# A change to a kernel

A Trainium2 kernel in Tile for eight cores. Each change is traced through the code before it is run; then its result is given, and at the end why.

## The inputs

From the reference program:

~~~python
kernel_name = 'mk_prb_d1_jaxref_r8_f93990'
~~~

The reference program's inputs, by name, type and shape, before any split over the cores:

~~~text
L0_attn_x: bfloat16 [4, 512, 128]
L0_attn_wq_lin: bfloat16 [128, 128]
L0_attn_bq_lin: bfloat16 [128]
L0_attn_wk_lin: bfloat16 [128, 128]
L0_attn_bk_lin: bfloat16 [128]
L0_attn_wv_lin: bfloat16 [128, 128]
L0_attn_bv_lin: bfloat16 [128]
L0_attn_wq_loc: bfloat16 [128, 128]
L0_attn_bq_loc: bfloat16 [128]
L0_attn_wk_loc: bfloat16 [128, 128]
L0_attn_bk_loc: bfloat16 [128]
L0_attn_wv_loc: bfloat16 [128, 128]
L0_attn_bv_loc: bfloat16 [128]
L0_attn_wo: bfloat16 [128, 128]
L0_attn_bo: bfloat16 [128]
L0_attn_wg1: bfloat16 [384, 128]
L0_attn_bg1: bfloat16 [128]
L0_attn_wg2: bfloat16 [128, 128]
L0_attn_bg2: bfloat16 [128]
L0_attn_rel_bias: bfloat16 [129, 16]
L0_attn_ln_g: bfloat16 [128]
L0_attn_ln_b: bfloat16 [128]
L0_ffn_ln_g: bfloat16 [128]
L0_ffn_ln_b: bfloat16 [128]
L0_ffn_abel_w: bfloat16 [128, 128]
L0_ffn_abel_b: bfloat16 [128]
L0_ffn_gate_w_moe: bfloat16 [128, 8]
L0_ffn_gate_b_moe: bfloat16 [8]
L0_ffn_w1: bfloat16 [8, 128, 512]
L0_ffn_b1: bfloat16 [8, 512]
L0_ffn_w2: bfloat16 [8, 512, 128]
L0_ffn_b2: bfloat16 [8, 128]
L0_ffn_gens: bfloat16 [3, 128, 128]
L0_ffn_mix_w: bfloat16 [256, 1]
L0_ffn_mix_b: bfloat16 [1]
~~~

## The kernel

This version passes the check below.

~~~python
import numpy as np
import ml_dtypes
import concourse.bass as bass
from concourse import mybir
from concourse.replica_groups import PhysicalAddress, get_dma_mask_from_physical, logical_to_physical_core_id
BF = mybir.dt.bfloat16
F32 = mybir.dt.float32
AF = mybir.ActivationFunctionType
OP = mybir.AluOpType
EPS = 1e-5
NEG = -1.0e30
NSQ = 4
DEN_LO, DEN_HI = 1e-25, 1e30
R8 = [list(range(8))]
def input_shard_spec():
    return {"L0_attn_x": (("core_a", "core_b"), None, None)}
def _consts():
    c = np.zeros((128, 256), np.float32)
    c[:, 0:128] = np.eye(128)
    c[:, 128:256] = np.eye(128)[::-1]
    d = np.zeros((128, 264), np.float32)
    d[:, 0:128] = 2.0 * np.eye(128)
    d[:, 128:256] = 0.5 * np.eye(128)
    d[:, 256:264] = 1.0
    d[0:32, 256] = 0.0
    d[96:128, 263] = 0.0
    return c.astype(ml_dtypes.bfloat16), d.astype(ml_dtypes.bfloat16)
def _consts32():
    c = np.zeros((128, 164), np.float32)
    c[:, 0:128] = np.eye(128)
    c[:, 128:144] = np.tile(np.arange(8), 2)[None, :]
    for i in range(4):
        c[:, 144 + i] = ((np.arange(128) // 8) % 4 == i) * 8.0 ** -0.5
    for i in range(16):
        c[8 * i:8 * i + 8, 148 + i] = 8.0 ** -0.5
    return c
def kernel(tc, ins, outs):
    nc = tc.nc
    A = {k[len("L0_attn_"):]: v for k, v in ins.items() if k.startswith("L0_attn_")}
    F = {k[len("L0_ffn_"):]: v for k, v in ins.items() if k.startswith("L0_ffn_")}
    out = outs[0]
    c_a, c_b = _consts()
    cba_d = nc.inline_tensor(c_a, "cba")
    cbb_d = nc.inline_tensor(c_b, "cbb")
    c32_d = nc.inline_tensor(_consts32(), "c32")
    neg_d = nc.inline_tensor(np.full((16, 126), NEG, np.float32).astype(ml_dtypes.bfloat16), "negs")
    V, S, G, PE = nc.vector, nc.scalar, nc.gpsimd, nc.tensor
    mm = PE.matmul
    pid_v = V.partition_id()
    own_v = pid_v % 2
    with (
        tc.sbuf_pool(name="sb", bufs=1) as sb,
        tc.tile_pool(name="dr", bufs=1, space=bass.MemoryType.DRAM) as dr,
        tc.psum_pool(name="pb", bufs=2) as pb,
        tc.psum_pool(name="pa", bufs=2) as pa,
        tc.psum_pool(name="pf", bufs=1) as pf,
        tc.psum_pool(name="px", bufs=1) as px,
    ):
        T = lambda shape, dt, name: sb.tile(shape, dt, name=name)
        big = lambda: pb.tile([128, 1024], F32, name="big")
        sml = lambda: pa.tile([128, 512], F32, name="sml")
        smlb = lambda: pa.tile([128, 512], BF, name="sml")
        ffb = lambda: pf.tile([128, 512], F32, name="ffb")
        ffbb = lambda: pf.tile([128, 512], BF, name="ffb")
        xpb = lambda: px.tile([128, 512], F32, name="xpb")
        xpbb = lambda: px.tile([128, 512], BF, name="xpb")
        S.preload_act_table_set("natural_log_exp_and_others")
        x_sb = T([128, 4, 128], BF, "x_sb")
        xr = A["x"][0].rearrange("(a p t) d -> p a t d", a=2, t=2)
        nc.sync.dma_start(out=x_sb[:, 0:2], in_=xr[:, 0])
        nc.scalar.dma_start(out=x_sb[:, 2:4], in_=xr[:, 1])
        tzd = dr.tile([16, 192], BF, name="tzd")
        rb = A["rel_bias"][:, :]
        nc.scalar.dma_start(out=tzd[:, 63:128], in_=bass.AP(rb.tensor, rb.offset + 96 * 16, [[1, 16], [-16, 65]]))
        tz_ap = tzd[:]
        nc.gpsimd.dma_start(out=bass.AP(tz_ap.tensor, tz_ap.offset, [[192, 16], [128, 2], [1, 63]]),
                            in_=neg_d[:, :].rearrange("h (a b) -> h a b", a=2))
        b1z = T([128, 128], BF, "b1z")
        V.memset(b1z[64:128, :], 0.0)
        wz = T([128, 512], BF, "wz")
        V.memset(wz[:], 0.0)
        hT = T([128, 576], BF, "hT")
        V.memset(hT[:, 0:32], 0.0)
        V.memset(hT[:, 544:576], 0.0)
        early = T([128, 2], BF, "early")
        V.memset(early[:, bass.ds(own_v, 1)], 0.0)
        brow = T([128, 4, 128], BF, "brow")
        one1 = T([128, 1], BF, "one1")
        onesf = T([128, 1], F32, "onesf")
        V.memset(onesf[:], 1.0)
        negone = T([128, 1], F32, "negone")
        V.memset(negone[:], -1.0)
        V.memset(one1[:], 1.0)
        V.memset(brow[:], 0.0)
        vcb = T([128, 12], BF, "vcb")
        vc = T([128, 12], F32, "vc")
        col = lambda i: vc[:, i:i + 1]
        bcol = lambda i: vcb[:, i:i + 1]
        LNG, LNB, BQL, BKL, FG, FB, BVL, BG1, BG2 = range(9)
        def vcol(i, v, eng):
            eng.dma_start(out=vcb[:, i:i + 1], in_=v[:].unsqueeze(1))
        def load(ap, shape, name, eng=nc.sync):
            t = T(shape, BF, name)
            eng.dma_start(out=t[:], in_=ap)
            return t
        ci = T([128, 256], BF, "ci")
        nc.sync.dma_start(out=ci[:], in_=cba_d[:, 0:256])
        ident, flip = ci[:, 0:128], ci[:, 128:256]
        vcol(LNG, A["ln_g"], nc.sync)
        vcol(LNB, A["ln_b"], nc.sync)
        wq_l = load(A["wq_loc"][:, :], [128, 128], "wq_l")
        wk_l = load(A["wk_loc"][:, :], [128, 128], "wk_l")
        c32 = T([128, 164], F32, "c32")
        nc.sync.dma_start(out=c32[:], in_=c32_d[:, :])
        ident32 = c32[:, 0:128]
        iota16 = c32[:, 128:144].rearrange("p (t e) -> p t e", t=2)
        vcol(BQL, A["bq_loc"], nc.gpsimd)
        vcol(BKL, A["bk_loc"], nc.gpsimd)
        vcol(FG, F["ln_g"], nc.gpsimd)
        vcol(FB, F["ln_b"], nc.gpsimd)
        nc.gpsimd.dma_start(out=b1z[0:32, :], in_=F["b1"].rearrange("e (c f) -> (e c) f", f=128))
        nc.gpsimd.dma_start(out=b1z[32:64, :], in_=F["b1"].rearrange("e (c f) -> (e c) f", f=128))
        gbb = load(F["gate_b_moe"][:].unsqueeze(0).to_broadcast([128, 8]), [128, 8], "gbb", nc.gpsimd)
        nc.gpsimd.dma_start(out=brow[0:1, 0, :], in_=A["bk_lin"][:].unsqueeze(0))
        nc.gpsimd.dma_start(out=brow[0:1, 2, :], in_=A["bq_lin"][:].unsqueeze(0))
        wv_l = load(A["wv_loc"][:, :], [128, 128], "wv_l")
        wkv = T([128, 256], BF, "wkv")
        nc.sync.dma_start(out=wkv[:, 0:128], in_=A["wk_lin"][:, :])
        gens = T([128, 3, 128], BF, "gens")
        nc.sync.dma_start(out=gens[:], in_=F["gens"].rearrange("g p d -> p g d"))
        cb2 = T([128, 264], BF, "cb2")
        nc.sync.dma_start(out=cb2[:], in_=cbb_d[:, :])
        ident2, identh = cb2[:, 0:128], cb2[:, 128:256]
        nc.sync.dma_start(out=wkv[:, 128:256], in_=A["wv_lin"][:, :])
        bvb = load(A["bv_lin"][:].unsqueeze(0).to_broadcast([128, 128]), [128, 128], "bvb")
        gw = load(F["gate_w_moe"][:, :], [128, 8], "gw")
        wq = load(A["wq_lin"][:, :], [128, 128], "wq")
        w1 = T([128, 8, 512], BF, "w1")
        for e in range(0, 8, 2):
            nc.sync.dma_start(out=w1[:, e:e + 2, :], in_=F["w1"][e:e + 2].rearrange("e p f -> p e f"))
        vcol(BVL, A["bv_loc"], nc.sync)
        vcol(BG1, A["bg1"], nc.sync)
        vcol(BG2, A["bg2"], nc.sync)
        wg1 = T([128, 3, 128], BF, "wg1")
        nc.sync.dma_start(out=wg1[:], in_=A["wg1"].rearrange("(c p) d -> p c d", p=128))
        b2 = load(F["b2"][:, :], [8, 128], "b2")
        bob = load(A["bo"][:].unsqueeze(0).to_broadcast([128, 128]), [128, 128], "bob")
        w2 = T([128, 8, 4, 128], BF, "w2")
        for e in range(0, 8, 2):
            nc.sync.dma_start(out=w2[:, e:e + 2, :, :], in_=F["w2"][e:e + 2].rearrange("e (c p) d -> p e c d", p=128))
            if e == 0:
                wg2 = load(A["wg2"][:, :], [128, 128], "wg2")
                wo = load(A["wo"][:, :], [128, 128], "wo")
                aw = load(F["abel_w"][:, :], [128, 128], "aw")
                nc.sync.dma_start(out=brow[0:1, 3, :], in_=F["abel_b"][:].unsqueeze(0))
                mwa = load(F["mix_w"][0:128, :].rearrange("a c -> c a").to_broadcast([128, 128]), [128, 128], "mwa")
                mwc = load(F["mix_w"][128:256, :], [128, 1], "mwc")
                mbb = load(F["mix_b"][:].unsqueeze(0).to_broadcast([128, 1]), [128, 1], "mbb")
        BT = T([128, 16, 64], BF, "BT")
        base_ap = tzd[:]
        nc.scalar.dma_start(out=BT[:], in_=bass.AP(base_ap.tensor, base_ap.offset, [[1, 128], [192, 16], [1, 64]]))
        E_ = mybir.EngineType
        with tc.manual_schedule(engines={E_.PE, E_.DVE, E_.Activation, E_.Pool}):
            def warm(n, N=512):
                for _ in range(n):
                    mm(pwarm[:, 0:N], lhsT=wz[:, 0:128], rhs=wz[:, 0:N], start=True, stop=True)
            pwarm = ffb()
            st = T([128, 4, 6], F32, "st")
            mv = T([128, 4, 4], F32, "mv")
            vv = T([128, 4, 2], F32, "vv")
            xh = T([128, 4, 128], BF, "xh")
            psT = smlb()
            warm(9)
            for u in range(2):
                sl = slice(2 * u, 2 * u + 2)
                for t in (2 * u, 2 * u + 1):
                    V.bn_stats(st[:, t, :], x_sb[:, t, :])
                for t in (2 * u, 2 * u + 1):
                    V.bn_aggr(mv[:, t, 0:2], st[:, t, :])
                V.tensor_scalar(vv[:, sl, 0], mv[:, sl, 1], 1.0 + EPS, EPS * EPS, OP.mult, OP.add)
                V.tensor_scalar(vv[:, sl, 1], mv[:, sl, 1], EPS, None, OP.add)
                S.activation(vv[:, sl, :], vv[:, sl, :], AF.Ln)
                S.activation(mv[:, sl, 2:4], vv[:, sl, :], AF.Exp, scale=-0.5)
            S.copy(vc[:, 0:2], vcb[:, 0:2])
            for u in range(2):
                for t in (2 * u, 2 * u + 1):
                    V.tensor_scalar(xh[:, t, :], x_sb[:, t, :], mv[:, t, 0:1], mv[:, t, 2:3], OP.subtract, OP.mult)
                    PE.transpose(psT[:, t * 128:(t + 1) * 128], xh[:, t, :], ident)
                S.activation(hT[:, 32 + 256 * u:288 + 256 * u].rearrange("d (p t) -> d t p", t=2),
                             psT[:, 256 * u:256 * u + 256].rearrange("d (t p) -> d t p", t=2),
                             AF.Identity, bias=col(LNB), scale=col(LNG))
            mvo = T([128, 2, 4], F32, "mvo")
            V.tensor_copy(mvo[:], mv[:, bass.ds(own_v * 2, 2), :])
            xo = T([128, 2, 128], BF, "xo")
            V.tensor_copy(xo[:], x_sb[:, bass.ds(own_v * 2, 2), :])
            xho = T([128, 2, 128], F32, "xho")
            pso = xpb()
            for t in range(2):
                V.tensor_scalar(xho[:, t, :], xo[:, t, :], mvo[:, t, 0:1], mvo[:, t, 2:3], OP.subtract, OP.mult)
                PE.transpose(pso[:, t * 128:(t + 1) * 128], xho[:, t, :], ident32)
            V.tensor_copy(vc[:, 2:6], vcb[:, 2:6])
            hw = T([128, 320], BF, "hw")
            V.tensor_copy(hw[:], hT[:, bass.ds(own_v * 256, 320)])
            hown = hw[:, 32:288]
            pqq = sml()
            mm(pqq[:, 0:256], lhsT=wq_l[:, :], rhs=hown, start=True, stop=True)
            pk = sml()
            mm(pk[:, 0:320], lhsT=wk_l[:, :], rhs=hw[:, :], start=True, stop=True)
            warm(2)
            qT = T([128, 256], BF, "qT")
            S.activation(qT[:], pqq[:, 0:256], AF.Identity, bias=bcol(BQL))
            xnT32 = T([128, 256], F32, "xnT32")
            V.tensor_scalar(xnT32[:], pso[:, 0:256], col(FG), col(FB), OP.mult, OP.add)
            kT = T([128, 320], BF, "kT")
            V.tensor_scalar(kT[:], pk[:, 0:320], col(BKL), None, OP.add)
            qp = T([128, 4, 256], BF, "qp")
            for i in range(4):
                V.tensor_scalar(qp[:, i, :], qT[:], c32[:, 144 + i:145 + i], None, OP.mult)
            xnT = T([128, 256], BF, "xnT")
            V.tensor_copy(xnT[:], xnT32[:])
            P = T([128, 2, 2, 2, 2, 4, 64], BF, "P")
            scs = {}
            def score_bias(r, jp, first=True):
                if first:
                    scs[r, jp] = big()
                sc = scs[r, jp]
                for jj in range(2):
                    h0 = 4 * (2 * jp + jj) + 2 * r
                    rhs = BT[:, h0:h0 + 2, :].unsqueeze(2).to_broadcast([128, 2, 4, 64])
                    mm(sc[:, jj * 512:(jj + 1) * 512].rearrange("p (a b q) -> p a b q", a=2, b=4), lhsT=flip, rhs=rhs,
                       start=first, stop=True, skip_group_check=True)
            def scores(r, late=False):
                for ii in range(2):
                    for b in range(4):
                        for j in range(4):
                            i = 2 * r + ii
                            c0 = (j % 2) * 512 + ii * 256 + b * 64
                            mm(scs[r, j // 2][:, c0:c0 + 64], lhsT=kT[32 * j:32 * j + 32, 64 * b:64 * b + 128],
                               rhs=qp[32 * j:32 * j + 32, i, 64 * b:64 * b + 64], start=late and j >= 2 and ii == 0 and b == 0, stop=True,
                               skip_group_check=True)
            def exps(r, jp):
                S.activation(P[:, r, jp].rearrange("p j i b q -> p (j i b q)"), scs[r, jp][:], AF.Exp)
            xps = {}
            def xmm(s, XB):
                pp = sml()
                xps[s] = pp
                a, b = pp[:, 0:128], pp[:, 128:256]
                last = s == NSQ
                mm(a, lhsT=B2T[:] if s == 0 else XB[:, 1, :], rhs=U[:] if s == 0 else XB[:, 0, :], start=True, stop=not last)
                if last:
                    mm(a, lhsT=ident, rhs=ident, start=False, stop=True)
                mm(b, lhsT=U[:] if s == 0 else XB[:, 0, :], rhs=B2T[:] if s == 0 else XB[:, 1, :], start=True, stop=not last)
                if last:
                    mm(b, lhsT=ident, rhs=ident, start=False, stop=True)
            def xev(s, XB):
                XN = T([128, 2, 128], BF, f"XB{s + 1}")
                f = lambda t: t[:].rearrange("p a d -> p (a d)")
                V.scalar_tensor_tensor(f(XN), f(XB), 2.0 if s else 1.0, xps[s][:, 0:256], OP.mult, OP.add)
                return XN
            G.memset(brow[32:33, 0:4:2, :], 1.0)
            va = T([128, 4, 129], BF, "va")
            G.memset(va[:, :, 128:129], 1.0)
            sc2 = T([128, 2, 2], F32, "sc2")
            G.tensor_scalar(sc2[:, 0, :], mvo[:, :, 3], 2.0, 1.0, OP.mult, OP.add)
            G.tensor_tensor(sc2[:, 1, :], mvo[:, :, 3], mvo[:, :, 0], OP.mult)
            G.tensor_scalar(sc2[:, 1, :], sc2[:, 1, :], -2.0, None, OP.mult)
            base = T([128, 2, 128], F32, "base")
            for t in range(2):
                G.tensor_scalar(base[:, t, :], xo[:, t, :], sc2[:, 0, t:t + 1], sc2[:, 1, t:t + 1], OP.mult, OP.add)
            mask4 = T([128, 4], BF, "mask4")
            V.tensor_copy(mask4[:], cb2[:, bass.ds(own_v * 4 + 256, 4)])
            gw32 = T([128, 8], F32, "gw32")
            V.tensor_copy(gw32[:], gw[:])
            vl = T([128, 4, 16, 9], BF, "vl")
            V.tensor_copy(vl[:, :, :, 8], mask4[:].unsqueeze(2).to_broadcast([128, 4, 16]))
            G.tensor_copy(vc[:, 6:9], vcb[:, 6:9])
            bg2h = T([128, 1], F32, "bg2h")
            G.tensor_scalar(bg2h[:], col(BG2), 0.5, None, OP.mult)
            woh = T([128, 128], BF, "woh")
            G.tensor_scalar(woh[:], wo[:], 0.5, None, OP.mult)
            mbh = T([128, 1], F32, "mbh")
            G.tensor_scalar(mbh[:], mbb[:], 0.5, None, OP.mult)
            G.tensor_tensor(base[:], base[:], bob[:].unsqueeze(1).to_broadcast([128, 2, 128]), OP.add)
            score_bias(0, 0)
            scs[0, 1] = big()
            scores(0, late=True)
            score_bias(0, 1, first=False)
            exps(0, 0)
            exps(0, 1)
            psv2 = xpb()
            for b in range(4):
                mm(psv2[:, b * 128:(b + 1) * 128], lhsT=hw[:, 64 * b:64 * b + 128], rhs=wv_l[:, :], start=True, stop=True)
            V.tensor_copy(vl[:, :, :, 0:8], psv2[:].rearrange("p (b h d) -> p b h d", b=4, d=8))
            pkk = sml()
            mm(pkk[:].rearrange("p (t a) -> p t a", t=4), lhsT=one1[:, 0:1].to_broadcast([128, 128]), rhs=brow[:, 0:1, :].to_broadcast([128, 4, 128]),
               start=True, stop=True)
            for t in range(4):
                mm(pkk[:, t * 128:(t + 1) * 128], lhsT=hT[:, 32 + t * 128:160 + t * 128], rhs=wkv[:, 0:128], start=False, stop=True,
                   skip_group_check=True)
            pkk4 = pkk[:].rearrange("p (t a) -> p t a", t=4)
            ek = T([128, 4, 128], BF, "ek")
            S.activation(ek[:], pkk4, AF.Exp, bias=negone[:, 0:1])
            pl = ffb()
            for t in range(2):
                mm(pl[:, t * 8:t * 8 + 8], lhsT=xnT32[:, t * 128:(t + 1) * 128], rhs=gw32[:, :], start=True, stop=True)
            lg = T([128, 2, 8], F32, "lg")
            V.tensor_tensor(lg[:], pl[:, 0:16].rearrange("p (t e) -> p t e", t=2), gbb[:].unsqueeze(1).to_broadcast([128, 2, 8]), OP.add)
            mx8 = T([128, 2, 8], F32, "mx8")
            ix8 = T([128, 2, 8], mybir.dt.uint32, "ix8")
            for t in range(2):
                V.max(mx8[:, t, :], lg[:, t, :])
            pp_ = T([128, 2, 2], F32, "pp_")
            V.tensor_tensor(pp_[:, :, 0], mx8[:, :, 0], mx8[:, :, 1], OP.subtract)
            score_bias(1, 0)
            psq = ffb()
            mm(psq[:, 0:256], lhsT=brow[:, 2, :], rhs=one1[:, 0:1].to_broadcast([128, 256]), start=True, stop=False)
            mm(psq[:, 0:256], lhsT=wq[:, :], rhs=hown, start=False, stop=True)
            eq = T([128, 256], BF, "eq")
            S.activation(eq[:], psq[:, 0:256], AF.Exp, bias=negone[:, 0:1])
            pt = T([128, 2], F32, "pt")
            S.activation(pt[:], pp_[:, :, 0], AF.Exp, scale=-1.0)
            score_bias(1, 1)
            scores(1)
            exps(1, 0)
            exps(1, 1)
            pvv = sml()
            for t in range(4):
                mm(pvv[:, t * 128:(t + 1) * 128], lhsT=hT[:, 32 + t * 128:160 + t * 128], rhs=wkv[:, 128:256], start=True, stop=True)
            phk = T([128, 4, 128], BF, "phk")
            V.scalar_tensor_tensor(phk[:], ek[:], 1.0, pkk4, OP.min, OP.max)
            phq = T([128, 256], BF, "phq")
            V.scalar_tensor_tensor(phq[:], eq[:], 1.0, psq[:, 0:256], OP.min, OP.max)
            V.tensor_tensor(va[:, :, 0:128], pvv[:].rearrange("p (t a) -> p t a", t=4), bvb[:].unsqueeze(1).to_broadcast([128, 4, 128]),
                            OP.add)
            moe = T([128, 2, 128], F32, "moe")
            moeb = T([128, 2, 128], BF, "moeb")
            abel = T([128, 2, 128], F32, "abel")
            lab = T([128, 2, 2], F32, "lab")
            jun2 = T([128, 128], F32, "jun2")
            junk = T([128, 1, 2, 128], F32, "junk")
            hid = [T([128, 4, 256], BF, f"hid{e}") for e in range(8)]
            p1s = {}
            pes = {}
            def ffn1(e):
                p1_ = big()
                p1s[e] = p1_
                r0 = 4 * e
                for g in range(2):
                    rows, k = slice(32 * g, 32 * g + 32), r0 + 32 * g + 2 * g
                    mm(p1_[:, 512 * g:512 * g + 256], lhsT=b1z[rows, :], rhs=ident[rows, k:k + 1].to_broadcast([32, 256]),
                       start=True, stop=True)
                for c in range(4):
                    mm(p1_[:, c * 256:(c + 1) * 256], lhsT=w1[:, e, c * 128:(c + 1) * 128], rhs=xnT[:, :], start=(c % 2 == 1),
                       stop=True, skip_group_check=True)
            def gelu(e):
                p4 = p1s[e][:].rearrange("p (a b t) -> p a b t", a=2, b=2)
                S.activation(hid[e][:].rearrange("p (a b) t -> p a b t", b=2)[:, :, 0], p4[:, :, 0], AF.Gelu)
                for c in (1, 3):
                    S.activation(hid[e][:, c], p1s[e][:, c * 256:(c + 1) * 256], AF.Gelu, bias=b1c[:, 4 * e + c:4 * e + c + 1])
            def ffn2(e):
                pe = big() if e == 6 else ffb() if e in (1, 3, 5) else xpb()
                pes[e] = pe
                for t in range(2):
                    for c in range(4):
                        mm(pe[:, t * 128:(t + 1) * 128], lhsT=hid[e][:, c, t * 128:(t + 1) * 128], rhs=w2[:, e, c, :],
                           start=(c == 0), stop=(c == 3))
            def acc(e, ts=(0, 1)):
                for t in ts:
                    V.scalar_tensor_tensor((moeb if e == 5 else moe)[:, t, :], pes[e][:, t * 128:(t + 1) * 128], wd[:, t, e:e + 1], moe[:, t, :],
                                           OP.mult, OP.add)
            pv = xpb()
            pv4 = pv[:, 0:288].rearrange("p (t h e) -> p t h e", t=2, e=9)
            def values(r, jp):
                for j in (2 * jp, 2 * jp + 1):
                    for ii in range(2):
                        h = 4 * j + 2 * r + ii
                        for b in range(4):
                            p0 = 64 * (b % 2)
                            mm(pv4[p0:p0 + 64, b // 2, h, :], lhsT=P[:, r, j // 2, j % 2, ii, b, :], rhs=vl[:, b, h, :],
                               start=True, stop=True)
            psk = sml()
            def lin_kv():
                for t in range(4):
                    mm(psk[:, 0:129], lhsT=phk[:, t, :], rhs=va[:, t, :], start=(t == 0), stop=(t == 3))
            values(0, 0)
            values(0, 1)
            pbc = ffbb()
            PE.transpose(pbc[:, 0:128], b1z[:, :], ident)
            lin_kv()
            b1c = T([128, 32], F32, "b1c")
            V.tensor_copy(b1c[:], pbc[:, 0:32])
            kv = T([128, 129], BF, "kv")
            V.tensor_copy(kv[:], psk[:, 0:129])
            ffn1(0)
            gelu(0)
            XB = T([128, 2, 128], BF, "XB0")
            V.tensor_scalar(XB[:, 0], gens[:, bass.ds(pid_v % 3, 1), :].rearrange("p a d -> p (a d)"), 2.0 ** -NSQ, None, OP.mult)
            for t in range(2):
                V.max_index(ix8[:, t, :], mx8[:, t, :], lg[:, t, :])
            ixf = T([128, 2, 2], F32, "ixf")
            V.tensor_copy(ixf[:], ix8[:, :, 0:2])
            psn = sml()
            psn2 = psn[:, 0:258].rearrange("p (t e) -> p t e", t=2)
            for t in range(2):
                mm(psn2[:, t, :], lhsT=phq[:, t * 128:(t + 1) * 128], rhs=kv[:, :], start=True, stop=True)
            pgt = ffbb()
            PE.transpose(pgt[:, 0:128], XB[:, 0, :], ident)
            rd = T([128, 2], F32, "rd")
            V.tensor_scalar(rd[:], psn2[:, :, 128], 1e-6, None, OP.add)
            V.tensor_copy(XB[:, 1], pgt[:, 0:128])
            V.reciprocal(rd[:], rd[:])
            wd = T([128, 2, 8], F32, "wd")
            wa = T([128, 2, 8], F32, "wa")
            V.tensor_scalar(pp_[:, :, 0], pt[:], 1.0, None, OP.add)
            lin = T([128, 2, 128], BF, "lin")
            V.tensor_tensor(lin[:], psn2[:, :, 0:128], rd[:].unsqueeze(2).to_broadcast([128, 2, 128]), OP.mult)
            V.reciprocal(pp_[:, :, 0], pp_[:, :, 0])
            for k, w_ in ((0, wa), (1, wd)):
                V.tensor_tensor(w_[:], iota16, ixf[:, :, k:k + 1].to_broadcast([128, 2, 8]), OP.is_equal)
            V.tensor_tensor(pp_[:, :, 1], pp_[:, :, 0], pt[:], OP.mult)
            ffn1(1)
            gelu(1)
            values(1, 0)
            values(1, 1)
            pp = ffb()
            mm(pp[:, 0:128], lhsT=XB[:, 1, :], rhs=XB[:, 0, :], start=True, stop=True)
            mm(pp[:, 128:256], lhsT=XB[:, 0, :], rhs=XB[:, 1, :], start=True, stop=True)
            plt = smlb()
            for t in range(2):
                PE.transpose(plt[:, t * 128:(t + 1) * 128], lin[:, t, :], ident)
            for k, w_ in ((0, wa), (1, wd)):
                V.tensor_tensor(w_[:], w_[:], pp_[:, :, k:k + 1].to_broadcast([128, 2, 8]), OP.mult)
            rw = T([128, 2, 16], F32, "rw")
            V.reciprocal(rw[:], pv4[:, :, :, 8])
            V.tensor_tensor(wd[:], wd[:], wa[:], OP.add)
            win = T([128, 2, 16, 8], BF, "win")
            V.tensor_tensor(win[:], pv4[:, :, :, 0:8], rw[:].unsqueeze(3).to_broadcast([128, 2, 16, 8]), OP.mult)
            ffn1(2)
            gelu(2)
            okf = T([128, 2, 16], F32, "okf")
            cnt = T([128, 1], F32, "cnt")
            V.tensor_scalar(okf[:], pv4[:, :, :, 8], DEN_LO, None, OP.is_ge)
            V.scalar_tensor_tensor(okf[:], pv4[:, :, :, 8], DEN_HI, okf[:], OP.is_le, OP.mult, accum_out=cnt[:, 0:1])
            linT = T([128, 256], BF, "linT")
            V.tensor_copy(linT[:], plt[:, 0:256])
            pwt = sml()
            for t in range(2):
                PE.transpose(pwt[0:8, t * 128:(t + 1) * 128], wd[:, t, :], ident32)
            plw = smlb()
            for t in range(2):
                PE.transpose(plw[:, t * 128:(t + 1) * 128], win[:, t].rearrange("p h d -> p (h d)"), ident)
            wdT = T([8, 256], BF, "wdT")
            V.tensor_copy(wdT[:], pwt[0:8, 0:256])
            winT = T([128, 256], BF, "winT")
            V.tensor_scalar(winT[:], plw[:, 0:256], col(BVL), None, OP.add)
            ffn2(0)
            B2T = T([128, 128], BF, "B2T")
            V.tensor_copy(B2T[:], pp[:, 128:256])
            U = T([128, 128], BF, "U")
            u0 = T([128, 128], F32, "u0")
            V.scalar_tensor_tensor(u0[:], pp[:, 0:128], 0.25, XB[:, 0], OP.mult, OP.add)
            ffn1(3)
            gelu(3)
            pb2 = sml()
            for t in range(2):
                mm(pb2[:, t * 128:(t + 1) * 128], lhsT=wdT[:, t * 128:(t + 1) * 128], rhs=b2[:, :], start=True, stop=True)
            mm(pb2[0:1, 256:257], lhsT=cnt[:, 0:1], rhs=onesf[:, 0:1], start=True, stop=True)
            V.scalar_tensor_tensor(U[:], u0[:], 1.0 / 6.0, identh, OP.mult, OP.add)
            V.tensor_copy(moe[:].rearrange("p t d -> p (t d)"), pb2[:, 0:256])
            pg = sml()
            mm(pg[:, 0:256], lhsT=wg1[:, 2, :], rhs=hown, start=True, stop=False)
            mm(pg[:, 0:256], lhsT=wg1[:, 1, :], rhs=winT[:, :], start=False, stop=False)
            mm(pg[:, 0:256], lhsT=wg1[:, 0, :], rhs=linT[:, :], start=False, stop=True)
            badi = T([1, 1], mybir.dt.int32, "badi")
            V.tensor_scalar(badi[:], pb2[0:1, 256:257], 4095.5, None, OP.is_lt)
            g1 = T([128, 256], BF, "g1")
            V.tensor_scalar(g1[:], pg[:, 0:256], col(BG1), 0.0, OP.add, OP.max)
            xmm(0, XB)
            XB = xev(0, XB)
            acc(0)
            ffn1(4)
            gelu(4)
            ffn2(1)
            xmm(1, XB)
            XB = xev(1, XB)
            acc(1)
            dlt = T([128, 256], BF, "dlt")
            V.tensor_tensor(dlt[:], linT[:], winT[:], OP.subtract)
            sm_ = T([128, 256], BF, "sm_")
            V.tensor_tensor(sm_[:], linT[:], winT[:], OP.add)
            pg2 = sml()
            mm(pg2[:, 0:256], lhsT=wg2[:, :], rhs=g1[:, :], start=True, stop=True)
            th = T([128, 256], BF, "th")
            S.activation(th[:], pg2[:, 0:256], AF.Tanh, bias=bg2h[:, 0:1], scale=0.5)
            ffn1(5)
            gelu(5)
            xmm(2, XB)
            XB = xev(2, XB)
            ffn2(2)
            acc(2)
            xmm(3, XB)
            XB = xev(3, XB)
            ffn1(6)
            gelu(6)
            xmm(4, XB)
            XB = xev(4, XB)
            allx = T([128, 8, 256], BF, "allx")
            with tc.collective(replica_groups=R8, shared_outs=[allx[:]], sems=1, stream="rot") as cc:
                (rc0,) = cc.sems
                cc.remote_dma_broadcast_einops(allx[:], XB[:].rearrange("p a d -> p (a d)"), remote_sem=rc0,
                                               repeat="R p f -> S p R f")
                cc.wait_inc(rc0, 16, acquire=[allx[:]])
            V.tensor_tensor(dlt[:], dlt[:], th[:], OP.mult)
            mx = T([128, 256], BF, "mx")
            V.tensor_tensor(mx[:], sm_[:], dlt[:], OP.add)
            ffn2(3)
            acc(3)
            pab = sml()
            mm(pab[:, 0:256].rearrange("p (t d) -> p t d", t=2), lhsT=one1[:, 0:1].to_broadcast([128, 128]), rhs=brow[:, 3:4, :].to_broadcast([128, 2, 128]),
               start=True, stop=True)
            for t in range(2):
                mm(pab[:, t * 128:(t + 1) * 128], lhsT=xnT[:, t * 128:(t + 1) * 128], rhs=aw[:, :], start=False, stop=True,
                   skip_group_check=True)
            ffn1(7)
            S.activation(abel[:].rearrange("p t d -> p (t d)"), pab[:, 0:256], AF.Gelu)
            gelu(7)
            pao = sml()
            for t in range(2):
                mm(pao[:, t * 128:(t + 1) * 128], lhsT=mx[:, t:256:2], rhs=woh[:, :], start=True, stop=True)
            ba = T([128, 2, 128], F32, "ba")
            G.tensor_tensor(ba[:], base[:], abel[:], OP.add)
            ffn2(4)
            base2 = T([128, 2, 128], F32, "base2")
            V.tensor_tensor(base2[:], pao[:, 0:256].rearrange("p (t d) -> p t d", t=2), ba[:], OP.add)
            bad_r = nc.values_load(badi[0:1, 0:1], engines=[E_.PE, E_.DVE, E_.Activation, E_.Pool, E_.SP], min_val=0, max_val=1)
            with tc.If(bad_r > 0):
                fz = T([128, 4], BF, "fz")
                V.tensor_scalar(fz[:], mask4[:], -1.0, -NEG, OP.add, OP.mult)
                qh = T([128, 256], BF, "qh")
                smx, sdn = T([128, 2], F32, "smx"), T([128, 2], F32, "sdn")
                sx, sy, sp = T([128, 2, 128], F32, "sx"), T([128, 2, 128], F32, "sy"), T([128, 2, 128], BF, "sp")
                spT = T([128, 2, 128], BF, "spT")
                bc = lambda t: t[:].unsqueeze(2).to_broadcast([128, 2, 128])
                bth, vlh = T([128, 64], BF, "bth"), T([128, 4, 8], BF, "vlh")
                with tc.For_i(0, 16) as h:
                    V.tensor_scalar(qh[:], qT[:], c32[:, bass.ds(148 + h, 1)], None, OP.mult)
                    V.tensor_copy(bth[:], BT[:, bass.ds(h, 1), :].rearrange("p a q -> p (a q)"))
                    V.tensor_copy(vlh[:], vl[:, :, bass.ds(h, 1), 0:8].rearrange("p b a d -> p b (a d)"))
                    ps_ = sml()
                    for b in range(4):
                        o_ = ps_[64 * (b % 2):64 * (b % 2) + 64, 128 * (b // 2):128 * (b // 2) + 128]
                        mm(o_, lhsT=qh[:, 64 * b:64 * b + 64], rhs=kT[:, 64 * b:64 * b + 128], start=True, stop=False)
                        mm(o_, lhsT=bth[:, :], rhs=flip, start=False, stop=False)
                        mm(o_, lhsT=fz[:, b:b + 1].to_broadcast([128, 64]), rhs=ident, start=False, stop=True)
                    p3 = ps_[:, 0:256].rearrange("p (b k) -> p b k", b=2)
                    V.tensor_reduce(smx[:], p3, axis=mybir.AxisListType.X, op=OP.max)
                    V.tensor_tensor(sx[:], p3, bc(smx), OP.subtract)
                    S.activation(sx[:], sx[:], AF.Tanh, scale=0.5)
                    V.tensor_scalar(sy[:], sx[:], -1.0, 1.0, OP.mult, OP.add)
                    V.reciprocal(sy[:], sy[:])
                    V.scalar_tensor_tensor(sy[:], sx[:], 1.0, sy[:], OP.add, OP.mult)
                    V.tensor_reduce(sdn[:], sy[:], axis=mybir.AxisListType.X, op=OP.add)
                    V.reciprocal(sdn[:], sdn[:])
                    V.tensor_tensor(sp[:], sy[:], bc(sdn), OP.mult)
                    pT_ = smlb()
                    for u in range(2):
                        PE.transpose(pT_[:, 128 * u:128 * u + 128], sp[:, u, :], ident)
                    V.tensor_copy(spT[:].rearrange("p a q -> p (a q)"), pT_[:, 0:256])
                    po_ = sml()
                    for b in range(4):
                        mm(po_[64 * (b % 2):64 * (b % 2) + 64, 8 * (b // 2):8 * (b // 2) + 8], lhsT=spT[:, b // 2, 64 * (b % 2):64 * (b % 2) + 64],
                           rhs=vlh[:, b, :], start=True, stop=True)
                    V.tensor_copy(win[:, :, bass.ds(h, 1), :].rearrange("p t a d -> p t (a d)"), po_[:, 0:16].rearrange("p (t d) -> p t d", t=2))
                pw_ = smlb()
                for t in range(2):
                    PE.transpose(pw_[:, t * 128:(t + 1) * 128], win[:, t].rearrange("p h d -> p (h d)"), ident)
                V.tensor_scalar(winT[:], pw_[:, 0:256], col(BVL), None, OP.add)
                ph_ = sml()
                mm(ph_[:, 0:256], lhsT=wg1[:, 2, :], rhs=hown, start=True, stop=False)
                mm(ph_[:, 0:256], lhsT=wg1[:, 1, :], rhs=winT[:, :], start=False, stop=False)
                mm(ph_[:, 0:256], lhsT=wg1[:, 0, :], rhs=linT[:, :], start=False, stop=True)
                V.tensor_scalar(g1[:], ph_[:, 0:256], col(BG1), 0.0, OP.add, OP.max)
                pi_ = sml()
                mm(pi_[:, 0:256], lhsT=wg2[:, :], rhs=g1[:, :], start=True, stop=True)
                S.activation(th[:], pi_[:, 0:256], AF.Tanh, bias=bg2h[:, 0:1], scale=0.5)
                V.tensor_tensor(dlt[:], linT[:], winT[:], OP.subtract)
                V.tensor_tensor(sm_[:], linT[:], winT[:], OP.add)
                V.tensor_tensor(dlt[:], dlt[:], th[:], OP.mult)
                V.tensor_tensor(mx[:], sm_[:], dlt[:], OP.add)
                pj_ = sml()
                for t in range(2):
                    mm(pj_[:, t * 128:(t + 1) * 128], lhsT=mx[:, t:256:2], rhs=woh[:, :], start=True, stop=True)
                V.tensor_tensor(base2[:], pj_[:, 0:256].rearrange("p (t d) -> p t d", t=2), ba[:], OP.add)
            acc(4)
            G.tensor_tensor(junk[:, 0], abel[:], mwa[:].unsqueeze(1).to_broadcast([128, 2, 128]), OP.mult)
            ffn2(5)
            acc(5)
            pr = big()
            mm(pr[:, 0:128], lhsT=allx[:, 1, 0:128], rhs=allx[:, 0, 128:256], start=True, stop=True)
            mm(pr[:, 128:129], lhsT=allx[:, 2, 128:256], rhs=mwc[:, :], start=True, stop=True)
            e2u = T([128, 129], BF, "e2u")
            G.tensor_copy(e2u[:, 0:128], allx[:, 2, 0:128])
            e01T = T([128, 128], BF, "e01T")
            S.copy(e01T[:], pr[:, 0:128])
            S.copy(e2u[:, 128:129], pr[:, 128:129])
            for t in range(2):
                S.activation(jun2[:], junk[:, 0, t, :], AF.Copy, accum_out=lab[:, 0, t:t + 1])
            G.tensor_scalar(lab[:, 1, :], lab[:, 0, :], 0.5, mbh[:, 0:1], OP.mult, OP.add)
            ffn2(6)
            ys = T([128, 2, 2, 128], BF, "ys")
            for t in range(2):
                S.activation(ys[:, 0, t, :], pes[6][:, t * 128:(t + 1) * 128], AF.Copy, scale=wd[:, t, 6:7])
            ffn2(7)
            pz = sml()
            mm(pz[:, 0:129], lhsT=e01T[:, :], rhs=e2u[:, :], start=True, stop=True)
            rot = T([128, 129], BF, "rot")
            S.copy(rot[:], pz[:, 0:129])
            moeT = T([128, 256], BF, "moeT")
            d_ = T([128, 2, 128], F32, "d_")
            res = T([128, 2, 128], BF, "res")
            gt = T([128, 2], F32, "gt")
            pmts = [ffb(), sml()]
            for t in range(2):
                V.tensor_scalar(ys[:, 1, t, :], pes[7][:, t * 128:(t + 1) * 128], wd[:, t, 7:8], None, OP.mult)
            for t in range(2):
                mm(pmts[t][:, 0:128], lhsT=moeb[:, t, :], rhs=ident, start=True, stop=False)
            for k in range(2):
                for t in range(2):
                    mm(pmts[t][:, 0:128], lhsT=ys[:, k, t, :], rhs=ident, start=False, stop=k == 1)
            S.copy(moeT[:, 0:128], pmts[0][:, 0:128])
            V.tensor_copy(moeT[:, 128:256], pmts[1][:, 0:128])
            pns, pzs = [big(), big()], [pz, xpb()]
            for t in range(2):
                mm(pzs[t][:, 256:257], lhsT=moeT[:, t * 128:(t + 1) * 128], rhs=rot[:, 128:129], start=True, stop=True)
                mm(pns[t][:, 0:128], lhsT=moeT[:, t * 128:(t + 1) * 128], rhs=rot[:, 0:128], start=True, stop=True)
                S.activation(gt[:, t:t + 1], pzs[t][:, 256:257], AF.Tanh, bias=lab[:, 1, t:t + 1], scale=0.5)
                S.activation(gt[:, t:t + 1], gt[:, t:t + 1], AF.Copy, bias=0.5, scale=0.5)
                V.tensor_tensor(d_[:, t, :], pns[t][:, 0:128], abel[:, t, :], OP.subtract)
            for t in range(2):
                V.scalar_tensor_tensor(res[:, t, :], d_[:, t, :], gt[:, t:t + 1], base2[:, t, :], OP.mult, OP.add)
        every = T([128, 8, 256], BF, "every")
        G.memset(every[:], 0.0)
        with tc.collective(replica_groups=R8, shared_outs=[every[:]], sems=1, stream="out") as cc:
            (recv,) = cc.sems
            for arm in tc.SwitchCoreId([mybir.EngineType.Pool], n=128):
                rank = arm.logical % 8
                base_l = arm.logical - rank
                phys = [logical_to_physical_core_id(base_l + r, arm.node_id_4) for r in range(8)]
                masks = [get_dma_mask_from_physical(p, phys[0]) for p in phys]
                dst = PhysicalAddress.from_phys(phys[0], node_id=arm.node_id_4)
                cc.remote_dma(every[:, rank, :], res[:].rearrange("p t d -> p (t d)"), remote_sem=recv, pid=dst.pnc,
                              routing_id=dst.rid, dma_engine_mask=masks[rank])
                if rank == 0:
                    cc.wait_inc(recv, sum(bin(m).count("1") for m in masks), acquire=[every[:]])
        nc.sync.dma_start(out=out.rearrange("b (u p t) d -> p (b u) (t d)", p=128, t=2), in_=every[:])
~~~

## The check

Each version is built for the chip and then run in the instruction-level simulator with its race detector on. The run must end, and the outputs must be finite and agree with the reference within bounds. A version can fail by a data race, a semaphore race, a deadlock, NaN or inf, wrong values, a read of memory that it has not written, or a refusal by the build. The simulator fills memory that was never written with NaN and refuses most reads of bytes that still belong to an earlier tile. Tile gives a tile its slot at its first write; tiles of one tag take their slots in the order in which the code first writes them, while other ready work may be reordered; a deadlock over slots is found when the kernel is built. The race detector takes semaphore waits and drains, with what follows from them, as order. Queue order serves between TensorE's matmuls and transposes, except in the row-tile case below; on another engine it does not order a compute instruction's write after an earlier compute instruction's read, whatever the distance. It also counts as data races, when nothing orders them, two engines on one PSUM bank and 32-partition quadrant, reads included; two matmuls from different row tiles of one tiling mode into one bank and quadrant; and two Pool instructions in which different Q7 cores both read or both write the same 16 partitions, the cores being counted from each operand's start partition. A wait on an engine's compute instruction covers its earlier compute instructions. Most reads of SBUF or PSUM bytes last written under another tensor's name are refused, padding included.

## Change 1, to the kernel above

~~~diff
--- before.py
+++ after.py
@@ -76,7 +76,7 @@
         nc.gpsimd.dma_start(out=bass.AP(tz_ap.tensor, tz_ap.offset, [[192, 16], [128, 2], [1, 63]]),
                             in_=neg_d[:, :].rearrange("h (a b) -> h a b", a=2))
         b1z = T([128, 128], BF, "b1z")
-        V.memset(b1z[64:128, :], 0.0)
+        V.memset(b1z[:], 0.0)
         wz = T([128, 512], BF, "wz")
         V.memset(wz[:], 0.0)
         hT = T([128, 576], BF, "hT")
@@ -119,7 +119,6 @@
         vcol(FG, F["ln_g"], nc.gpsimd)
         vcol(FB, F["ln_b"], nc.gpsimd)
         nc.gpsimd.dma_start(out=b1z[0:32, :], in_=F["b1"].rearrange("e (c f) -> (e c) f", f=128))
-        nc.gpsimd.dma_start(out=b1z[32:64, :], in_=F["b1"].rearrange("e (c f) -> (e c) f", f=128))
         gbb = load(F["gate_b_moe"][:].unsqueeze(0).to_broadcast([128, 8]), [128, 8], "gbb", nc.gpsimd)
         nc.gpsimd.dma_start(out=brow[0:1, 0, :], in_=A["bk_lin"][:].unsqueeze(0))
         nc.gpsimd.dma_start(out=brow[0:1, 2, :], in_=A["bq_lin"][:].unsqueeze(0))
@@ -300,29 +299,19 @@
             pkk4 = pkk[:].rearrange("p (t a) -> p t a", t=4)
             ek = T([128, 4, 128], BF, "ek")
             S.activation(ek[:], pkk4, AF.Exp, bias=negone[:, 0:1])
-            pl = ffb()
-            for t in range(2):
-                mm(pl[:, t * 8:t * 8 + 8], lhsT=xnT32[:, t * 128:(t + 1) * 128], rhs=gw32[:, :], start=True, stop=True)
-            lg = T([128, 2, 8], F32, "lg")
-            V.tensor_tensor(lg[:], pl[:, 0:16].rearrange("p (t e) -> p t e", t=2), gbb[:].unsqueeze(1).to_broadcast([128, 2, 8]), OP.add)
-            mx8 = T([128, 2, 8], F32, "mx8")
-            ix8 = T([128, 2, 8], mybir.dt.uint32, "ix8")
-            for t in range(2):
-                V.max(mx8[:, t, :], lg[:, t, :])
-            pp_ = T([128, 2, 2], F32, "pp_")
-            V.tensor_tensor(pp_[:, :, 0], mx8[:, :, 0], mx8[:, :, 1], OP.subtract)
-            score_bias(1, 0)
-            psq = ffb()
+            psq = sml()
             mm(psq[:, 0:256], lhsT=brow[:, 2, :], rhs=one1[:, 0:1].to_broadcast([128, 256]), start=True, stop=False)
             mm(psq[:, 0:256], lhsT=wq[:, :], rhs=hown, start=False, stop=True)
             eq = T([128, 256], BF, "eq")
             S.activation(eq[:], psq[:, 0:256], AF.Exp, bias=negone[:, 0:1])
-            pt = T([128, 2], F32, "pt")
-            S.activation(pt[:], pp_[:, :, 0], AF.Exp, scale=-1.0)
+            score_bias(1, 0)
             score_bias(1, 1)
             scores(1)
             exps(1, 0)
             exps(1, 1)
+            pl = ffb()
+            for t in range(2):
+                mm(pl[:, t * 8:t * 8 + 8], lhsT=xnT32[:, t * 128:(t + 1) * 128], rhs=gw32[:, :], start=True, stop=True)
             pvv = sml()
             for t in range(4):
                 mm(pvv[:, t * 128:(t + 1) * 128], lhsT=hT[:, 32 + t * 128:160 + t * 128], rhs=wkv[:, 128:256], start=True, stop=True)
@@ -330,6 +319,16 @@
             V.scalar_tensor_tensor(phk[:], ek[:], 1.0, pkk4, OP.min, OP.max)
             phq = T([128, 256], BF, "phq")
             V.scalar_tensor_tensor(phq[:], eq[:], 1.0, psq[:, 0:256], OP.min, OP.max)
+            lg = T([128, 2, 8], F32, "lg")
+            V.tensor_tensor(lg[:], pl[:, 0:16].rearrange("p (t e) -> p t e", t=2), gbb[:].unsqueeze(1).to_broadcast([128, 2, 8]), OP.add)
+            mx8 = T([128, 2, 8], F32, "mx8")
+            ix8 = T([128, 2, 8], mybir.dt.uint32, "ix8")
+            for t in range(2):
+                V.max(mx8[:, t, :], lg[:, t, :])
+            pp_ = T([128, 2, 2], F32, "pp_")
+            V.tensor_tensor(pp_[:, :, 0], mx8[:, :, 0], mx8[:, :, 1], OP.subtract)
+            pt = T([128, 2], F32, "pt")
+            S.activation(pt[:], pp_[:, :, 0], AF.Exp, scale=-1.0)
             V.tensor_tensor(va[:, :, 0:128], pvv[:].rearrange("p (t a) -> p t a", t=4), bvb[:].unsqueeze(1).to_broadcast([128, 4, 128]),
                             OP.add)
             moe = T([128, 2, 128], F32, "moe")
@@ -341,21 +340,23 @@
             hid = [T([128, 4, 256], BF, f"hid{e}") for e in range(8)]
             p1s = {}
             pes = {}
+            PE_BIAS = (0, 1)
             def ffn1(e):
                 p1_ = big()
                 p1s[e] = p1_
                 r0 = 4 * e
-                for g in range(2):
-                    rows, k = slice(32 * g, 32 * g + 32), r0 + 32 * g + 2 * g
-                    mm(p1_[:, 512 * g:512 * g + 256], lhsT=b1z[rows, :], rhs=ident[rows, k:k + 1].to_broadcast([32, 256]),
+                pe_bias = e in PE_BIAS
+                if pe_bias:
+                    mm(p1_[:, 0:512], lhsT=b1z[:, :], rhs=ident[:, r0:r0 + 2].unsqueeze(2).to_broadcast([128, 2, 256]),
                        start=True, stop=True)
                 for c in range(4):
-                    mm(p1_[:, c * 256:(c + 1) * 256], lhsT=w1[:, e, c * 128:(c + 1) * 128], rhs=xnT[:, :], start=(c % 2 == 1),
+                    mm(p1_[:, c * 256:(c + 1) * 256], lhsT=w1[:, e, c * 128:(c + 1) * 128], rhs=xnT[:, :], start=(c >= 2 or not pe_bias),
                        stop=True, skip_group_check=True)
             def gelu(e):
-                p4 = p1s[e][:].rearrange("p (a b t) -> p a b t", a=2, b=2)
-                S.activation(hid[e][:].rearrange("p (a b) t -> p a b t", b=2)[:, :, 0], p4[:, :, 0], AF.Gelu)
-                for c in (1, 3):
+                pe_bias = e in PE_BIAS
+                if pe_bias:
+                    S.activation(hid[e][:, 0:2].rearrange("p c t -> p (c t)"), p1s[e][:, 0:512], AF.Gelu)
+                for c in range(2 if pe_bias else 0, 4):
                     S.activation(hid[e][:, c], p1s[e][:, c * 256:(c + 1) * 256], AF.Gelu, bias=b1c[:, 4 * e + c:4 * e + c + 1])
             def ffn2(e):
                 pe = big() if e == 6 else ffb() if e in (1, 3, 5) else xpb()
@@ -384,6 +385,7 @@
                     mm(psk[:, 0:129], lhsT=phk[:, t, :], rhs=va[:, t, :], start=(t == 0), stop=(t == 3))
             values(0, 0)
             values(0, 1)
+            ffn1(0)
             pbc = ffbb()
             PE.transpose(pbc[:, 0:128], b1z[:, :], ident)
             lin_kv()
@@ -391,7 +393,6 @@
             V.tensor_copy(b1c[:], pbc[:, 0:32])
             kv = T([128, 129], BF, "kv")
             V.tensor_copy(kv[:], psk[:, 0:129])
-            ffn1(0)
             gelu(0)
             XB = T([128, 2, 128], BF, "XB0")
             V.tensor_scalar(XB[:, 0], gens[:, bass.ds(pid_v % 3, 1), :].rearrange("p a d -> p (a d)"), 2.0 ** -NSQ, None, OP.mult)
@@ -399,6 +400,8 @@
                 V.max_index(ix8[:, t, :], mx8[:, t, :], lg[:, t, :])
             ixf = T([128, 2, 2], F32, "ixf")
             V.tensor_copy(ixf[:], ix8[:, :, 0:2])
+            values(1, 0)
+            values(1, 1)
             psn = sml()
             psn2 = psn[:, 0:258].rearrange("p (t e) -> p t e", t=2)
             for t in range(2):
@@ -420,8 +423,6 @@
             V.tensor_tensor(pp_[:, :, 1], pp_[:, :, 0], pt[:], OP.mult)
             ffn1(1)
             gelu(1)
-            values(1, 0)
-            values(1, 1)
             pp = ffb()
             mm(pp[:, 0:128], lhsT=XB[:, 1, :], rhs=XB[:, 0, :], start=True, stop=True)
             mm(pp[:, 128:256], lhsT=XB[:, 0, :], rhs=XB[:, 1, :], start=True, stop=True)
@@ -437,6 +438,12 @@
             V.tensor_tensor(win[:], pv4[:, :, :, 0:8], rw[:].unsqueeze(3).to_broadcast([128, 2, 16, 8]), OP.mult)
             ffn1(2)
             gelu(2)
+            B2T = T([128, 128], BF, "B2T")
+            V.tensor_copy(B2T[:], pp[:, 128:256])
+            U = T([128, 128], BF, "U")
+            u0 = T([128, 128], F32, "u0")
+            V.scalar_tensor_tensor(u0[:], pp[:, 0:128], 0.25, XB[:, 0], OP.mult, OP.add)
+            V.scalar_tensor_tensor(U[:], u0[:], 1.0 / 6.0, identh, OP.mult, OP.add)
             okf = T([128, 2, 16], F32, "okf")
             cnt = T([128, 1], F32, "cnt")
             V.tensor_scalar(okf[:], pv4[:, :, :, 8], DEN_LO, None, OP.is_ge)
@@ -449,24 +456,23 @@
             plw = smlb()
             for t in range(2):
                 PE.transpose(plw[:, t * 128:(t + 1) * 128], win[:, t].rearrange("p h d -> p (h d)"), ident)
+            ffn1(3)
             wdT = T([8, 256], BF, "wdT")
             V.tensor_copy(wdT[:], pwt[0:8, 0:256])
+            xmm(0, XB)
+            XB = xev(0, XB)
             winT = T([128, 256], BF, "winT")
             V.tensor_scalar(winT[:], plw[:, 0:256], col(BVL), None, OP.add)
             ffn2(0)
-            B2T = T([128, 128], BF, "B2T")
-            V.tensor_copy(B2T[:], pp[:, 128:256])
-            U = T([128, 128], BF, "U")
-            u0 = T([128, 128], F32, "u0")
-            V.scalar_tensor_tensor(u0[:], pp[:, 0:128], 0.25, XB[:, 0], OP.mult, OP.add)
-            ffn1(3)
+            xmm(1, XB)
+            XB = xev(1, XB)
             gelu(3)
             pb2 = sml()
             for t in range(2):
                 mm(pb2[:, t * 128:(t + 1) * 128], lhsT=wdT[:, t * 128:(t + 1) * 128], rhs=b2[:, :], start=True, stop=True)
             mm(pb2[0:1, 256:257], lhsT=cnt[:, 0:1], rhs=onesf[:, 0:1], start=True, stop=True)
-            V.scalar_tensor_tensor(U[:], u0[:], 1.0 / 6.0, identh, OP.mult, OP.add)
             V.tensor_copy(moe[:].rearrange("p t d -> p (t d)"), pb2[:, 0:256])
+            ffn1(4)
             pg = sml()
             mm(pg[:, 0:256], lhsT=wg1[:, 2, :], rhs=hown, start=True, stop=False)
             mm(pg[:, 0:256], lhsT=wg1[:, 1, :], rhs=winT[:, :], start=False, stop=False)
@@ -475,14 +481,12 @@
             V.tensor_scalar(badi[:], pb2[0:1, 256:257], 4095.5, None, OP.is_lt)
             g1 = T([128, 256], BF, "g1")
             V.tensor_scalar(g1[:], pg[:, 0:256], col(BG1), 0.0, OP.add, OP.max)
-            xmm(0, XB)
-            XB = xev(0, XB)
             acc(0)
-            ffn1(4)
             gelu(4)
+            xmm(2, XB)
+            XB = xev(2, XB)
             ffn2(1)
-            xmm(1, XB)
-            XB = xev(1, XB)
+            ffn1(5)
             acc(1)
             dlt = T([128, 256], BF, "dlt")
             V.tensor_tensor(dlt[:], linT[:], winT[:], OP.subtract)
@@ -490,20 +494,17 @@
             V.tensor_tensor(sm_[:], linT[:], winT[:], OP.add)
             pg2 = sml()
             mm(pg2[:, 0:256], lhsT=wg2[:, :], rhs=g1[:, :], start=True, stop=True)
-            th = T([128, 256], BF, "th")
-            S.activation(th[:], pg2[:, 0:256], AF.Tanh, bias=bg2h[:, 0:1], scale=0.5)
-            ffn1(5)
-            gelu(5)
-            xmm(2, XB)
-            XB = xev(2, XB)
-            ffn2(2)
-            acc(2)
             xmm(3, XB)
             XB = xev(3, XB)
             ffn1(6)
-            gelu(6)
+            th = T([128, 256], BF, "th")
+            S.activation(th[:], pg2[:, 0:256], AF.Tanh, bias=bg2h[:, 0:1], scale=0.5)
+            gelu(5)
+            ffn2(2)
+            acc(2)
             xmm(4, XB)
             XB = xev(4, XB)
+            gelu(6)
             allx = T([128, 8, 256], BF, "allx")
             with tc.collective(replica_groups=R8, shared_outs=[allx[:]], sems=1, stream="rot") as cc:
                 (rc0,) = cc.sems
~~~

### Trace

1. Hunks in order.
 - `V.memset(b1z[:], 0.0)` widens from partitions 64–127 to all 128; the second `b1` DMA into `b1z[32:64]` goes.
 - `psq` moves from tag `ffb` to `sml`, ahead of `score_bias(1, 0)`; `pl` moves after `exps(1, 1)`; `lg`, `mx8`, `pp_`, `pt` move after `phq`.
 - `ffn1`/`gelu` get `PE_BIAS = (0, 1)`: one K=128 bias matmul over bank 0, and ScalarE biases elsewhere.
 - `ffn1(0)` goes before `pbc`; `values(1, *)` before `psn`.
 - `B2T`, `u0`, `U` move after `gelu(2)`.
 - `ffn1(3..6)`, `xmm`/`xev` 0–4, `th` and `gelu(5)`, `gelu(6)` are interleaved anew.

2. b1z bytes. `V.memset(b1z[:], 0.0)` writes everything, then `nc.gpsimd.dma_start(out=b1z[0:32, :], ...)` overwrites rows 0–31. The overlap is a write after write that Tile tracks and waits on. Rows 32–127 are zero, so neither the K=128 matmul nor the transpose sees NaN. No reader still needs a copy in rows 32–63: the `rows` slice is gone and `b1c` takes only `pbc[:, 0:32]`.

3. Bias matmul for e=0. `rhs=ident[:, 0:2].unsqueeze(2).to_broadcast([128, 2, 256])` has 512 moving columns. The output `p1_[:, 0:512]` is 512 fp32 = 2 KiB, one bank, aligned at the start of a two-bank tile. Column t of half c receives the sum over k of b1z[k, f]·[k = r0 + c], which is b1 row 4e+c. For e=1, r0=4, giving rows 4 and 5. The output is 2-D while rhs is 3-D; other calls rearrange the output to match. Is that refused? Element counts agree and both are ordinary access patterns; the Trainium skill does not say that ranks must match. A small risk of refusal remains.

4. Accumulate flags. For e in {0, 1}: c=0 and c=1 have `start=False`, adding onto bits that the bias matmul set; c=2 and c=3 have `start=True` in bank 1. The start of c=3 clears bank 1's bits but not c=2's data, and nothing later accumulates there. For e=2..7 all four start; c=1 clears bits under c=0, whose data is already final. Right values. The old row tiles (partitions 0 and 32) disappear, so no row-tile conflict can arise here.

5. gelu. For e=0,1 chunks 0–1 take no bias (already added) and chunks 2–3 take `b1c[:, 4e+2]` and `b1c[:, 4e+3]`. For e=2, `range(0, 4)` uses columns 8–11; for e=7, columns 28–31. The name `b1c` is bound before the first call `gelu(0)`, and `V.tensor_copy(b1c[:], pbc[:, 0:32])` writes it. Every chunk is biased exactly once.

6. Tag `sml`, two slots, in order of first write: psT, pqq, pk, pkk, psq, pvv, psk, psn, plt, pwt, plw, xmm0, xmm1, pb2, pg, xmm2, pg2, xmm3, xmm4, pab, pao. psq takes pk's slot, read by `kT` long before. pvv now needs pkk's slot (or psq's), and the last reader of pkk is `phk`, written after pvv's matmuls. Does this lock?
 - PE stops at pvv until `phk` has run on VectorE.
 - VectorE's previous instruction is the `vl` copy, which needs `psv2`, done by then. `phk` needs `ek`, ScalarE's instruction right after `exps(0, 1)`, which needs only pkk.
 - The `lg` that would need `pl` comes after `phk`, and `pl` precedes pvv on PE anyway.
 So nothing before `phk` depends on pvv: PE waits on VectorE, VectorE on ScalarE, ScalarE on past PE work. No cycle; the cost is only a stall.

7. The rest of `sml`. psk needs psq free: `eq`, then `phq`. ScalarE runs `ek`, `eq`, `exps(1,0)`, `exps(1,1)`, `pt`; `eq` precedes anything that waits on pvv. psn follows `va`, plt follows `kv`, pwt follows `rd` and `lin`, plw follows `linT`. xmm0 follows `wdT`, which the diff leaves just ahead of it. xmm1 follows `xev(0)`, which is the last reader of xmm0's tile and waits on nothing later. pb2 follows `winT` and pg follows `xev(1)`. xmm2 needs pb2 free: the `moe` copy and `badi`, both earlier. pg2 follows `g1`; xmm3 follows `xev(2)`. xmm4 follows `xev(3)`, the last reader of xmm3's tile. All close.

8. Tag `big`, two slots. `score_bias(1, 0)` needs `exps(0, 0)`; ffn1(0) and ffn1(1) need `exps(1, 0)` and `exps(1, 1)`. ffn1(2) needs gelu(0), ffn1(3) needs gelu(1), ffn1(4) gelu(2), ffn1(5) gelu(3), ffn1(6) gelu(4), ffn1(7) gelu(5). In the new text each gelu stands earlier: gelu(4) is before `ffn1(5)`, and gelu(5) comes before the collective. `pr` then takes gelu(6)'s tile and ffn2(6) takes gelu(7)'s. No tile waits on a later consumer.

9. Tags `ffb` and `xpb`, one slot each. ffb: pwarm, pl, pbc, pgt, pp, ffn2(1). pbc needs `lg`, which stands on VectorE before `va` and whose `pl` is written before pvv. pp is freed by `B2T` and `u0`, ahead of ffn2(1). xpb: pso, psv2, pv, ffn2(0), ffn2(2). pv's last readers are `win`, `okf` and the `cnt` instruction; ffn2(0) follows them. ffn2(2) needs `acc(0)`, earlier, with `moe` and `wd` already written.

10. Moved values. `U` is built where Python's `XB` is still XB0, as before, then xmm(0) uses `B2T` and `U`. `xev(0)` and `xev(1)` rebind in order, and the collective takes XB5 from `xev(4)`. `values(1, *)` reads `P[:, 1]`, written by `exps(1, *)`; its 9-column outputs all start and never accumulate, so cleared bits in pv's bank do not matter. `pt` keeps its value, and its reader `V.tensor_scalar(pp_[:, :, 0], pt[:], 1.0, ...)` is still later.

11. Bank sharing between engines. pkk is read by `ek` on ScalarE and by `phk` on VectorE, but `phk` takes `ek` as input, so the reads are ordered; likewise `eq` before `phq` on psq. pl and p1 tiles have one reading engine each. ScalarE still does its Exp and Ln work before Gelu, and table loads come with a pass of the compiler.

12. Weighing. No unordered access, wrong flag or unwritten read was found. The riskiest new access is pvv taking pkk's slot ahead of `phk` in the text; `V.scalar_tensor_tensor(phk[:], ek[:], 1.0, pkk4, OP.min, OP.max)` has no dependence on pvv, which closes it. The rank mismatch in the bias matmul is a lesser doubt. The version should pass.

Verdict before the run: it passes the check (chance of passing: 76 in 100).

### Result

The version passed the check.

## Why change 1 passed

A near version deadlocked:

~~~text
concourse.bass_interp.DeadlockException: Deadlock detected!
Tile sml_607 (needed by I-608, InstMatmult from kernel.py::248) is waiting for a slot of tag 'sml' (without tag= or offset=, a tile's tag is its name) of pool 'pa' (bufs=2); all of that tag's slots are held by sml_596, sml_599.
If the tiles on a line above must be live at the same time, raise bufs= for their tag or give some of them another tag.
Core 0, ins I-609, InstMatmult from kernel.py::251 deadlocked waiting for instruction I-608, InstMatmult from kernel.py::248 to start in instruction I-609
[cut]
~~~

From that version to this one:

~~~diff
--- before.py
+++ after.py
@@ -458,8 +458,8 @@
                 PE.transpose(plw[:, t * 128:(t + 1) * 128], win[:, t].rearrange("p h d -> p (h d)"), ident)
             ffn1(3)
+            wdT = T([8, 256], BF, "wdT")
+            V.tensor_copy(wdT[:], pwt[0:8, 0:256])
             xmm(0, XB)
             XB = xev(0, XB)
-            wdT = T([8, 256], BF, "wdT")
-            V.tensor_copy(wdT[:], pwt[0:8, 0:256])
             winT = T([128, 256], BF, "winT")
             V.tensor_scalar(winT[:], plw[:, 0:256], col(BVL), None, OP.add)
@@ -498,7 +498,7 @@
             XB = xev(3, XB)
             ffn1(6)
-            gelu(5)
             th = T([128, 256], BF, "th")
             S.activation(th[:], pg2[:, 0:256], AF.Tanh, bias=bg2h[:, 0:1], scale=0.5)
+            gelu(5)
             ffn2(2)
             acc(2)
~~~

The easiest break was the order of `xmm(0, XB)`, `xev(0, XB)` and `wdT`'s copy. Tag `sml` of pool `pa` has two slots. When `xmm(0, XB)` first writes its tile, the two latest earlier ones are `pwt` and `plw`; `pwt`'s slot comes free only after its one reader, `V.tensor_copy(wdT[:], pwt[0:8, 0:256])`.

In the near version `XB = xev(0, XB)` stood on VectorE ahead of that copy, inside `manual_schedule`. The first matmul waited for a slot, `xev` waited for the matmul, and the copy that frees the slot waited behind `xev`: a cycle. The message shows a matmul, I-608, lacking a slot of `sml`, all held by sml_596 and sml_599, and I-609 waiting behind it. The numbers match `pwt` and `plw`: two transposes follow each tile, then come `ffn1(3)`'s tile and four matmuls, which brings the count to 607 for `xmm(0, XB)`'s tile and 608 for its first matmul. Lines 248 and 251 are the `mm(a` and `mm(b` of `xmm`.

Here the copy stands before `xmm(0, XB)`, so it waits only for `pwt`'s transposes. `winT` may stay after `xev`, since `xmm(0, XB)` takes `pwt`'s slot, not `plw`'s.

The other difference, `th` before `gelu(5)`, does not close a cycle either way: `gelu(5)` needs only `ffn1(5)` and `b1c`, `th` needs only `pg2` and `bg2h`, and none of these waits for the other of the two.

The deciding rule is that a new tile waits for a slot of its tag until a holder's last reader has run, and that under `manual_schedule` this closes a cycle if that reader stands, on its own engine, behind an instruction that waits for the new tile; the slot wait is shown by the message.

On a chip. No chip run of this version is shown, and a pass in the simulator leaves that open.

The trace in hindsight. Step 7 decided it: "xmm0 follows `wdT`, which the diff leaves just ahead of it" is the order the near version lacked; `winT` stands ahead of xmm1 in both versions. Step 6 walks the start of `sml` correctly, and steps 8 and 9 the other tags. Step 12 named `pvv` as the riskiest access; the near version's run shows the tighter place was xmm0, which step 7 had closed. The pass settles step 3's doubt: the build takes the 2-D output with the 3-D rhs.

To carry over. When matmul chains are moved among evacuations in a hand-ordered schedule, check for each new tile of a two-slot tag that the copy freeing its slot stands, on its own engine, before any instruction that waits for the new tile.
